# A change to a kernel

A Trainium2 kernel in Tile for eight cores. Each change is traced through the code before it is run; then its result is given, and at the end why.

## The inputs

From the reference program:

~~~python
kernel_name = 'mk_cond_seq_d1_seqx_r4_a1ac83'
~~~

The reference program's inputs, by name, type and shape, before any split over the cores:

~~~text
x: bfloat16 [8, 512, 256]
cond_1024: bfloat16 [8, 256]
L0_cond_ln1_w: bfloat16 [256]
L0_cond_ln1_b: bfloat16 [256]
L0_cond_ln2_w: bfloat16 [256]
L0_cond_ln2_b: bfloat16 [256]
L0_cond_wq: bfloat16 [256, 256]
L0_cond_bq: bfloat16 [256]
L0_cond_wk: bfloat16 [256, 256]
L0_cond_bk: bfloat16 [256]
L0_cond_wv: bfloat16 [256, 256]
L0_cond_bv: bfloat16 [256]
L0_cond_wo: bfloat16 [256, 256]
L0_cond_bo: bfloat16 [256]
L0_cond_wt_attn: bfloat16 [256, 512]
L0_cond_bt_attn: bfloat16 [512]
L0_cond_wt_ffn: bfloat16 [256, 512]
L0_cond_bt_ffn: bfloat16 [512]
L0_cond_w1: bfloat16 [256, 1024]
L0_cond_b1: bfloat16 [1024]
L0_cond_w2: bfloat16 [1024, 256]
L0_cond_b2: bfloat16 [256]
~~~

## The kernel

This version passes the check below.

~~~python
import numpy as np
from contextlib import ExitStack
from concourse import bass, mybir, masks
from concourse.libnrt import PhysicalAddress, logical_to_physical_core_id
from concourse.kernels.custom_comms.operand import get_peer_info
DT = mybir.dt
BF = DT.bfloat16
F32 = DT.float32
AF = mybir.ActivationFunctionType
OP = mybir.AluOpType
AX = mybir.AxisListType
ET = mybir.EngineType
P = "L0_cond_"
EPS = 1e-5
def input_shard_spec():
    return {
        "x": (("core_a", "core_b", "hbm"), None, None),
        "cond_1024": (("core_a", "core_b", "hbm"), None),
    }
def chip_cores(arm):
    base = arm.logical - arm.logical % 8
    return arm.logical % 8, [
        PhysicalAddress.from_phys(logical_to_physical_core_id(base + r, arm.node_id_4), node_id=arm.node_id_4)
        for r in range(8)
    ]
def kernel(tc, ins, outs):
    nc = tc.nc
    out = outs[0]
    W = {k[len(P):]: v for k, v in ins.items() if k.startswith(P)}
    with ExitStack() as es:
        const = es.enter_context(tc.sbuf_pool(name="const", bufs=1))
        work = es.enter_context(tc.sbuf_pool(name="work", bufs=2))
        ppool = es.enter_context(tc.sbuf_pool(name="ppool", bufs=14))
        pS = es.enter_context(tc.psum_pool(name="pS", bufs=2))
        pE = es.enter_context(tc.psum_pool(name="pE", bufs=3))
        pO = es.enter_context(tc.psum_pool(name="pO", bufs=1))
        every = const.tile([128, 8, 4, 256], BF, name="every")
        def row(ap, n):
            return ap[:].rearrange("(a b) -> a b", b=n)
        def wide(nm, c, d):
            t = const.tile([128, c, d], BF, name="w_" + nm)
            return t, W[nm][:, :].rearrange("(c p) d -> p c d", p=128)
        x = const.tile([128, 4, 256], BF, name="x")
        crows = const.tile([2, 128], BF, name="crows")
        rows = const.tile([8, 128], BF, name="rows")
        rows2 = const.tile([18, 128], BF, name="rows2")
        qkrows = const.tile([8, 128], BF, name="qkrows")
        b1rows = const.tile([8, 128], BF, name="b1rows")
        brow = const.tile([1, 256], BF, name="brow")
        b2b = const.tile([128, 256], BF, name="b2b")
        rowoff = {}
        for base, lst in ((2, (("ln1_w", 2), ("ln1_b", 2), ("bt_attn", 4))),
                          (10, (("ln2_w", 2), ("ln2_b", 2), ("bt_ffn", 4), ("b1", 8), ("bv", 2)))):
            for nm, k in lst:
                rowoff[nm] = (base, k)
                base += k
        def load_row(eng, nm):
            o, k = rowoff[nm]
            t, o = (rows, o - 2) if o < 10 else (rows2, o - 10)
            eng.dma_start(out=t[o:o + k, :], in_=row(W[nm], 128))
        def load_qk(eng, i, nm):
            eng.dma_start(
                out=qkrows[4 * i:4 * i + 4, :].rearrange("g (j e) -> g j e", e=32)[:, :, 1:17],
                in_=W[nm][:].rearrange("(g j e) -> g j e", g=4, e=16))
        wta, wta_d = wide("wt_attn", 2, 512)
        w_q, wq_d = wide("wq", 2, 256)
        w_k, wk_d = wide("wk", 2, 256)
        wv, wv_d = wide("wv", 2, 256)
        wo, wo_d = wide("wo", 2, 256)
        wtf, wtf_d = wide("wt_ffn", 2, 512)
        w1, w1_d = wide("w1", 2, 1024)
        w2, w2_d = wide("w2", 8, 256)
        dummy = const.tile([128, 512], BF, name="dummy")
        nc.vector.memset(dummy[:], 0.0)
        nc.vector.memset(qkrows[:], 0.0)
        epsc = const.tile([128, 1], F32, name="epsc")
        nc.vector.memset(epsc[:], EPS)
        xsrc = ins["x"][0, :, :].rearrange("(p t) d -> p t d", t=4)
        nc.sync.dma_start(out=x[:, 0:2, :], in_=xsrc[:, 0:2, :])
        nc.scalar.dma_start(out=x[:, 2:4, :], in_=xsrc[:, 2:4, :])
        nc.gpsimd.dma_start(out=w_k[:], in_=wk_d)
        nc.sync.dma_start(out=crows[:], in_=ins["cond_1024"][0, :].rearrange("(a b) -> a b", b=128))
        nc.scalar.dma_start(out=wta[:], in_=wta_d)
        load_row(nc.sync, "bt_attn")
        load_row(nc.sync, "ln1_w")
        load_row(nc.sync, "ln1_b")
        nc.gpsimd.dma_start(out=w_q[:], in_=wq_d)
        nc.scalar.preload_act_table_set("natural_log_exp_and_others")
        ident = const.tile([128, 128], BF, name="ident")
        masks.make_identity(nc, ident[:])
        load_qk(nc.gpsimd, 1, "bk")
        load_qk(nc.gpsimd, 0, "bq")
        kadd = const.tile([128, 4], F32, name="kadd")
        nc.gpsimd.memset(kadd[:], 0.0)
        for j in range(4):
            nc.gpsimd.memset(kadd[32 * j:32 * j + 1, :], 1.0)
        wqp = const.tile([128, 2, 16, 32], BF, name="wqp")
        wkp = const.tile([128, 2, 16, 32], BF, name="wkp")
        nc.vector.memset(wkp[:], 0.0)
        nc.vector.memset(wqp[:], 0.0)
        ones = const.tile([1, 128], BF, name="ones")
        nc.vector.memset(ones[:], 1.0)
        for c in range(2):
            nc.gpsimd.tensor_copy(wkp[:, c, :, 1:17], w_k[:, c, :].rearrange("p (h e) -> p h e", e=16))
        for c in range(2):
            nc.gpsimd.tensor_copy(wqp[:, c, :, 1:17], w_q[:, c, :].rearrange("p (h e) -> p h e", e=16))
        nms = []
        for i in range(4):
            t = const.tile([128, 4, 32], BF, name=f"nm{i}")
            nc.gpsimd.memset(t[:], 0.0)
            nms.append(t)
        vaug = const.tile([128, 4, 16, 17], BF, name="vaug")
        nc.gpsimd.memset(vaug[:, :, :, 16:17], 1.0)
        cc = es.enter_context(tc.collective(replica_groups=[list(range(8))], shared_outs=[every[:]], sems=4))
        nc.sync.dma_start(out=wv[:], in_=wv_d)
        for nm in ("bt_ffn", "ln2_w", "ln2_b", "bv", "b1"):
            load_row(nc.sync, nm)
        nc.sync.dma_start(out=wtf[:], in_=wtf_d)
        nc.sync.dma_start(out=wo[:], in_=wo_d)
        nc.sync.dma_start(out=brow[:], in_=row(W["bo"], 256))
        nc.sync.dma_start(out=w1[:], in_=w1_d)
        nc.sync.dma_start(out=w2[:], in_=w2_d)
        nc.sync.dma_start(out=b1rows[:], in_=row(W["b1"], 128))
        nc.sync.dma_start(out=b2b[:], in_=W["b2"][:].partition_broadcast(128))
        vec = const.tile([128, 28], F32, name="vec")
        vecb = const.tile([128, 28], BF, name="vecb")
        qkb = const.tile([128, 8], F32, name="qkb")
        def col(nm):
            o, k = rowoff[nm]
            return vec[:, o:o + k]
        def modvec_pe(wt, nm, ps=None):
            if ps is None:
                ps = pE.tile([128, 4], F32, name="ps_t" + nm, tag="E")
            for j in range(4):
                for c in range(2):
                    nc.tensor.matmul(ps[:, j:j + 1], wt[:, c, j * 128:(j + 1) * 128], vecb[:, c:c + 1], start=(c == 0), stop=(c == 1))
            return ps
        def modvec_dve(ps, btname, wname, bname, nm):
            u = const.tile([128, 4], F32, name="u" + nm)
            nc.vector.tensor_add(u[:], ps[:, 0:4], col(btname))
            A = const.tile([128, 2], F32, name="A" + nm)
            B = const.tile([128, 2], F32, name="B" + nm)
            nc.vector.scalar_tensor_tensor(A[:], u[:, 2:4], 1.0, col(wname), op0=OP.add, op1=OP.mult)
            nc.vector.scalar_tensor_tensor(B[:], u[:, 2:4], 1.0, col(bname), op0=OP.add, op1=OP.mult)
            nc.vector.tensor_add(B[:], B[:], u[:, 0:2])
            return A, B
        es.enter_context(tc.manual_schedule(engines={ET.PE, ET.Activation, ET.DVE}))
        OM = pO.tile([128, 512], F32, name="OM")
        def warm_e(n):
            for _ in range(n):
                ps = pE.tile([128, 512], F32, name="E", tag="E")
                nc.tensor.matmul(ps[:], dummy[:, 0:128], dummy[:], start=True, stop=True)
        def warm(n):
            for _ in range(n):
                S = pS.tile([128, 2, 512], F32, name="S", tag="S")
                nc.tensor.matmul(S[:, 0, :], dummy[:, 0:128], dummy[:], start=True, stop=True)
        z = const.tile([128, 4, 256], BF, name="z")
        st = const.tile([128, 4, 6], F32, name="st1")
        mv = const.tile([128, 4, 2], F32, name="mv1")
        rs = const.tile([128, 4], F32, name="rs1")
        warm(7)
        ps_c = pE.tile([128, 2], BF, name="ps_c", tag="E")
        nc.tensor.transpose(ps_c[:], crows[:, :], ident[0:2, 0:2])
        nc.scalar.copy(vecb[:, 0:2], ps_c[:])
        ps1 = modvec_pe(wta, "1")
        warm(2)
        ps_r = pE.tile([128, 8], BF, name="ps_r", tag="E")
        nc.tensor.transpose(ps_r[:], rows[:, :], ident[0:8, 0:8])
        warm(2)
        for t in range(4):
            nc.vector.bn_stats(st[:, t, :], x[:, t, :])
        for t in range(4):
            nc.vector.bn_aggr(mv[:, t, :], st[:, t, :])
        nc.scalar.activation(rs[:], mv[:, :, 1], AF.Ln, bias=epsc[:, 0:1])
        nc.scalar.activation(rs[:], rs[:], AF.Exp, scale=-0.5)
        nc.vector.tensor_copy(vec[:, 2:10], ps_r[:])
        A1, B1 = modvec_dve(ps1, "bt_attn", "ln1_w", "ln1_b", "1")
        for t in range(4):
            nc.vector.tensor_scalar(z[:, t, :], x[:, t, :], mv[:, t, 0:1], rs[:, t:t + 1], op0=OP.subtract, op1=OP.mult)
        ps_q = pE.tile([128, 512], BF, name="ps_q", tag="E")
        nc.tensor.transpose(ps_q[:, 0:8], qkrows[:, :], ident[0:8, 0:8])
        nc.scalar.copy(qkb[:, 0:4], ps_q[:, 0:4])
        xnT = const.tile([128, 2, 512], BF, name="xnT")
        zT = [pE.tile([128, 512], BF, name=f"zT{c}", tag="E") for c in range(2)]
        for t in range(4):
            for c in range(2):
                nc.tensor.transpose(zT[c][:, t * 128:(t + 1) * 128], z[:, t, c * 128:(c + 1) * 128], ident[:])
        nc.vector.tensor_scalar(xnT[:, 0, :], zT[0][:], A1[:, 0:1], B1[:, 0:1], op0=OP.mult, op1=OP.add)
        nc.scalar.activation(xnT[:, 1, :], zT[1][:], AF.Identity, bias=B1[:, 1:2], scale=A1[:, 1:2])
        nc.vector.tensor_add(qkb[:, 4:8], ps_q[:, 4:8], kadd[:])
        warm(3)
        qT = [const.tile([128, 512], BF, name=f"qT{i}") for i in range(4)]
        kT = [const.tile([128, 512], BF, name=f"kT{i}") for i in range(4)]
        def proj(which, hg, eng, t0=0, t1=4):
            wp, lst, off = (wqp, qT, 0) if which == "q" else (wkp, kT, 4)
            ts_ = slice(t0 * 128, t1 * 128)
            ps = pE.tile([128, 512], F32, name="ps_qk", tag="E")
            for c in range(2):
                nc.tensor.matmul(ps[:, ts_], wp[:, c, 4 * hg:4 * hg + 4, :].rearrange("p h e -> p (h e)"), xnT[:, c, ts_], start=(c == 0), stop=(c == 1))
            bias = qkb[:, off + hg:off + hg + 1]
            if eng == "v":
                nc.vector.tensor_scalar_add(lst[hg][:, ts_], ps[:, ts_], bias)
            else:
                nc.scalar.activation(lst[hg][:, ts_], ps[:, ts_], AF.Identity, bias=bias)
        def vproj(half):
            ps = pE.tile([128, 2, 256], F32, name="ps_v", tag="E")
            for i in range(2):
                kt = 2 * half + i
                for c in range(2):
                    nc.tensor.matmul(ps[:, i, :], xnT[:, c, kt * 128:(kt + 1) * 128], wv[:, c, :], start=(c == 0), stop=(c == 1))
            nc.scalar.copy(vaug[:, 2 * half:2 * half + 2, :, 0:16], ps[:].rearrange("p k (h e) -> p k h e", e=16))
        proj("k", 0, "a")
        proj("q", 0, "v", 0, 1)
        proj("k", 1, "a")
        proj("q", 1, "v", 0, 1)
        xb = const.tile([128, 4, 256], F32, name="xb")
        L = {}
        def late1():
            ps = OM[:, 0:9].bitcast(BF)
            nc.tensor.transpose(ps, rows2[:, :], ident[0:18, 0:18])
            nc.scalar.copy(vecb[:, 10:28], ps)
            nc.scalar.copy(vec[:, 10:28], ps)
        def late2():
            modvec_pe(wtf, "2", OM[:, 0:4])
        def late3():
            L["AB2"] = modvec_dve(OM[:, 0:4], "bt_ffn", "ln2_w", "ln2_b", "2")
            L["A2s"] = const.tile([128, 2], F32, name="A2s")
            nc.gpsimd.tensor_scalar_mul(L["A2s"][:], L["AB2"][0][:], 1.0 / 16)
        def late4():
            ps = OM[:, 0:256]
            o = rowoff["bv"][0]
            for c in range(2):
                nc.tensor.matmul(ps, vecb[:, o + c:o + c + 1].to_broadcast([128, 128]), wo[:, c, :], start=(c == 0), stop=False)
            nc.tensor.matmul(ps, ones[:, :], brow[:, :], start=False, stop=True)
            bob = const.tile([128, 256], F32, name="bob")
            nc.scalar.copy(bob[:], ps)
            for t in range(4):
                nc.gpsimd.tensor_add(xb[:, t, :], bob[:], x[:, t, :])
        x1 = const.tile([128, 4, 256], F32, name="x1")
        x1b = const.tile([128, 4, 256], F32, name="x1b")
        x2T = const.tile([128, 2, 512], BF, name="x2T")
        hT = const.tile([128, 8, 512], BF, name="hT")
        y = const.tile([128, 4, 256], BF, name="y")
        O = OM[:, 0:272].rearrange("p (h e) -> p h e", e=17)
        mT = OM[:, 272:400]
        Pb, Q2 = {}, {}
        flip = {}
        def pair(p):
            u = p // 2
            return u // 4, u % 4, 2 * ((p % 2) ^ flip[u])
        def s_pe(p):
            qt, hg, j0 = pair(p)
            S = pS.tile([128, 2, 512], F32, name="S", tag="S")
            for i in range(2):
                r = slice(32 * (j0 + i), 32 * (j0 + i) + 17)
                nc.tensor.matmul(S[:, i, :], qT[hg][r, qt * 128:(qt + 1) * 128], kT[hg][r, :], start=True, stop=True)
            return S
        def s_max(p, S):
            qt, hg, j0 = pair(p)
            nc.vector.tensor_reduce(nms[hg][:, j0:j0 + 2, 0], S[:], axis=AX.X, op=OP.max, negate=True)
        def shift(u):
            qt, hg = u // 4, u % 4
            nc.tensor.matmul(mT, nms[hg][:].rearrange("p j e -> p (j e)"), ident[:], start=True, stop=False)
            nc.tensor.matmul(mT, ident[:], qT[hg][:, qt * 128:(qt + 1) * 128], start=False, stop=True)
            q2 = work.tile([128, 128], BF, name="q2", bufs=4)
            nc.scalar.copy(q2[:], mT)
            Q2[u] = q2
        Et = {}
        def scoresT_pe(p, wide=False):
            qt, hg, j0 = pair(p)
            if wide:
                ps = pS.tile([128, 2, 4, 128], F32, name="Ew", tag="S")
                Et[p] = ps, [ps[:, i] for i in range(2)]
            else:
                Et[p] = None, [pE.tile([128, 4, 128], F32, name="E", tag="E")[:] for i in range(2)]
            for kt in range(4):
                for i in range(2):
                    r = slice(32 * (j0 + i), 32 * (j0 + i) + 17)
                    nc.tensor.matmul(Et[p][1][i][:, kt, :], kT[hg][r, kt * 128:(kt + 1) * 128], Q2[p // 2][r, :], start=True, stop=True)
        def scoresT_act(p):
            j0 = pair(p)[2]
            both, each = Et[p]
            if both is not None:
                Pt = work.tile([128, 2, 4, 128], BF, name="Pw")
                nc.scalar.activation(Pt[:], both[:], AF.Exp, scale=0.25)
                Pb[(p // 2, j0)], Pb[(p // 2, j0 + 1)] = Pt[:, 0], Pt[:, 1]
                return
            for i in range(2):
                Pt = ppool.tile([128, 4, 128], BF, name="Pt")
                nc.scalar.activation(Pt[:], each[i], AF.Exp, scale=0.25)
                Pb[(p // 2, j0 + i)] = Pt[:]
        def scoresT(p):
            scoresT_pe(p)
            scoresT_act(p)
        def av(u, js=range(4)):
            hg = u % 4
            for j in js:
                Pt = Pb[(u, j)]
                h = 4 * hg + j
                for kt in range(4):
                    nc.tensor.matmul(O[:, h, :], Pt[:, kt, :], vaug[:, kt, h, :], start=(kt == 0), stop=(kt == 3))
        on = const.tile([128, 4, 16, 16], BF, name="on")
        oT = const.tile([128, 4, 2, 128], BF, name="oT")
        z2 = const.tile([128, 4, 256], BF, name="z2")
        st2 = const.tile([128, 4, 6], F32, name="st2")
        mv2 = const.tile([128, 4, 2], F32, name="mv2")
        rs2 = const.tile([128, 4], F32, name="rs2")
        hsel = const.tile([8, 8, 128], BF, name="hsel")
        nc.gpsimd.tensor_copy(hsel[:], ident[0:8, 0:8].unsqueeze(2).to_broadcast([8, 8, 128]))
        def norm(t, h0=0, h1=16):
            rec = work.tile([128, h1 - h0], F32, name=f"rec{h1 - h0}")
            nc.vector.reciprocal(rec[:], O[:, h0:h1, 16])
            nc.vector.tensor_mul(on[:, t, h0:h1], O[:, h0:h1, 0:16], rec[:].unsqueeze(2).to_broadcast([128, h1 - h0, 16]))
        def oT_pe(ps, t0, t1):
            for t in range(t0, t1):
                o = on[:, t].rearrange("p h e -> p (h e)")
                for c in range(2):
                    nc.tensor.transpose(ps[:, t - t0, c, :], o[:, c * 128:(c + 1) * 128], ident[:])
        def oT_out(ps, t0, t1):
            nc.vector.tensor_copy(oT[:, t0:t1], ps)
        def wo_pe(ps, t0, t1):
            for t in range(t0, t1):
                for c in range(2):
                    nc.tensor.matmul(ps[:, t - t0, :], oT[:, t, c, :], wo[:, c, :], start=(c == 0), stop=(c == 1))
        def wo_out(ps, t0, t1):
            nc.vector.tensor_add(x1[:, t0:t1, :], ps, xb[:, t0:t1, :])
            for t in range(t0, t1):
                nc.vector.bn_stats(st2[:, t, :], x1[:, t, :])
            for t in range(t0, t1):
                nc.vector.bn_aggr(mv2[:, t, :], st2[:, t, :])
            nc.gpsimd.tensor_add(x1b[:, t0:t1, :], x1[:, t0:t1, :], b2b[:].unsqueeze(1).to_broadcast([128, t1 - t0, 256]))
        def rstd_act(t0, t1):
            nc.scalar.activation(rs2[:, t0:t1], mv2[:, t0:t1, 1], AF.Ln, bias=epsc[:, 0:1])
            nc.scalar.activation(rs2[:, t0:t1], rs2[:, t0:t1], AF.Exp, scale=-0.5)
        def rstd_dve(t):
            I32 = DT.int32
            v = work.tile([128, 1], F32, name="nv")
            g = work.tile([128, 1], F32, name="ng")
            w = work.tile([128, 1], F32, name="nw")
            nc.vector.tensor_scalar_add(v[:], mv2[:, t, 1:2], EPS)
            nc.vector.tensor_scalar(g[:].bitcast(I32), v[:].bitcast(I32), -0.5, float(0x5F3759DF), op0=OP.mult, op1=OP.add)
            for c, o in ((-3.0, g[:]), (-12.0, rs2[:, t:t + 1])):
                nc.vector.scalar_tensor_tensor(w[:], g[:], v[:, 0:1], g[:], op0=OP.mult, op1=OP.mult)
                nc.vector.scalar_tensor_tensor(o, w[:], c, g[:], op0=OP.add, op1=OP.mult)
        def z2_out(t0, t1):
            for t in range(t0, t1):
                nc.vector.tensor_scalar(z2[:, t, :], x1[:, t, :], mv2[:, t, 0:1], rs2[:, t:t + 1], op0=OP.subtract, op1=OP.mult)
        def z2T_pe(ps, t0, t1):
            for c in range(2):
                for t in range(t0, t1):
                    nc.tensor.transpose(ps[:, c, t - t0, :], z2[:, t, c * 128:(c + 1) * 128], ident[:])
        def z2T_out(ps, t0, t1, scaled=False):
            A2, B2 = L["AB2"]
            A2 = L["A2s"] if scaled else A2
            for c in range(2):
                nc.vector.tensor_scalar(x2T[:, c, t0 * 128:t1 * 128], ps[:, c].rearrange("p t q -> p (t q)"),
                                        A2[:, c:c + 1], B2[:, c:c + 1], op0=OP.mult, op1=OP.add)
        def w1_pe(ps, f, t0, t1, start=True, stop=True):
            for c in range(2):
                nc.tensor.matmul(ps, w1[:, c, f * 128:(f + 1) * 128], x2T[:, c, t0 * 128:t1 * 128], start=start and c == 0, stop=stop and c == 1)
        def gelu3(ps, f):
            o = rowoff["b1"][0] + f
            nc.scalar.activation(hT[:, f, 0:384], ps, AF.Gelu, bias=vec[:, o:o + 1])
        def w2_pe(ps, f, t, start, stop):
            nc.tensor.matmul(ps, hT[:, f, t * 128:(t + 1) * 128], w2[:, f, :], start=start, stop=stop)
        outv = out[:, :, :].rearrange("r (p t) d -> p r t d", t=4)
        def ship(i, t0, t1):
            for arm in tc.SwitchCoreId([ET.Pool, ET.SP], n=128):
                rank, pas = chip_cores(arm)
                masks_ = [None] + [get_peer_info(pas[r], pas[0]).peer_dma_mask for r in range(1, 8)]
                far = [r > 0 and bin(masks_[r]).count("1") < 16 for r in range(8)]
                if rank == 0:
                    if i == 0:
                        cc.wait_entry_barrier(synchronizes=[])
                    nc.sync.dma_start(out=outv[:, 0, t0:t1, :], in_=y[:, t0:t1, :])
                    for k in range(2):
                        rs_ = [r for r in range(1, 8) if far[r] == bool(k)]
                        inc = sum(bin(masks_[r]).count("1") for r in rs_)
                        if not rs_:
                            continue
                        runs = [[rs_[0], rs_[0] + 1]]
                        for r in rs_[1:]:
                            if r == runs[-1][1]:
                                runs[-1][1] += 1
                            else:
                                runs.append([r, r + 1])
                        cc.wait_inc(cc.sems[2 * i + k], inc, acquire=[every[:, a:b, t0:t1, :] for a, b in runs])
                        for a, b in runs:
                            nc.sync.dma_start(out=outv[:, a:b, t0:t1, :], in_=every[:, a:b, t0:t1, :])
                else:
                    p = get_peer_info(arm.pa, pas[0])
                    cc.remote_dma(every[:, rank, t0:t1, :], y[:, t0:t1, :], remote_sem=cc.sems[2 * i + far[rank]],
                                  pid=p.peer_pid, routing_id=p.peer_routing_id, dma_engine_mask=p.peer_dma_mask)
        plan = {}
        def at(t, fn, *a):
            plan.setdefault(t, []).append((fn, a))
        NP = 32
        LAG = 4
        at(0, proj, "k", 2, "a")
        at(0, proj, "q", 2, "a", 0, 1)
        at(1, proj, "k", 3, "a")
        at(1, proj, "q", 3, "a", 0, 1)
        at(2, vproj, 0)
        at(2, proj, "q", 0, "a", 1, 4)
        at(3, vproj, 1)
        at(3, proj, "q", 1, "a", 1, 4)
        at(1, late1)
        at(3, late2)
        at(4, late3)
        at(4, proj, "q", 2, "a", 1, 4)
        at(5, late4)
        at(6, proj, "q", 3, "a", 1, 4)
        for u in range(15):
            at(2 * u + LAG + 2, av, u)
        R = {}
        def sslot(shape, dt, nm):
            return pS.tile(shape, dt, name=nm, tag="S")
        def a1():
            R["oT"] = pE.tile([128, 3, 2, 128], BF, name="oT_ps", tag="E")
            oT_pe(R["oT"], 0, 3)
            oT_out(R["oT"][:], 0, 3)
        for t in range(NP):
            if t % 2 == 1 and t >= 3:
                shift(t // 2 - 1)
            if t % 8 == 5 and t > 8:
                norm(t // 8 - 1)
            if t % 2 == 0:
                flip[t // 2] = 1 - pair(t - LAG)[2] // 2 if t >= LAG else 0
            S = s_pe(t)
            if t >= LAG:
                scoresT(t - LAG)
            s_max(t, S)
            for fn, a in plan.pop(t, []):
                fn(*a)
        scoresT_pe(28)
        scoresT_pe(29, True)
        scoresT_act(28)
        a1()
        shift(15)
        scoresT_act(29)
        scoresT_pe(30)
        av(13)
        scoresT_act(30)
        scoresT_pe(31, True)
        R["wo"] = sslot([128, 3, 256], F32, "wo_ps")
        wo_pe(R["wo"], 0, 3)
        wo_out(R["wo"][:], 0, 3)
        av(14)
        norm(3, 0, 12)
        scoresT_act(31)
        rstd_act(0, 3)
        j0 = pair(30)[2]
        av(15, (j0, j0 + 1))
        av(15, (2 - j0, 3 - j0))
        norm(3, 12, 16)
        warm_e(2)
        ps = pE.tile([128, 1, 2, 128], BF, name="oT_ps3", tag="E")
        oT_pe(ps, 3, 4)
        oT_out(ps[:], 3, 4)
        z2_out(0, 3)
        OW = OM[:, 0:256].rearrange("p (t d) -> p t d", t=1)
        wo_pe(OW, 3, 4)
        wo_out(OW, 3, 4)
        R["z2"] = sslot([128, 2, 3, 128], BF, "z2_ps")
        z2T_pe(R["z2"], 0, 3)
        z2T_out(R["z2"], 0, 3)
        hp = {}
        def h_s():
            f = len(hp)
            ps = sslot([128, 2, 512], F32, "h_ps2")
            hp[f], hp[f + 1] = ps[:, 0, 0:384], ps[:, 1, 0:384]
        def h_e():
            hp[len(hp)] = pE.tile([128, 512], F32, name="h_ps", tag="E")[:, 0:384]
        def w1g(f):
            w1_pe(hp[f], f, 0, 3)
            gelu3(hp[f], f)
        h_s()
        w1g(0)
        w1g(1)
        h_s()
        w1g(2)
        w1g(3)
        rstd_dve(3)
        z2_out(3, 4)
        h_e()
        w1g(4)
        OZ = OM[:, 0:128].bitcast(BF).rearrange("p (c t q) -> p c t q", c=2, t=1)
        h_e()
        w1g(5)
        z2T_pe(OZ, 3, 4)
        z2T_out(OZ, 3, 4, True)
        h_e()
        w1g(6)
        h_e()
        w1g(7)
        yp = sslot([128, 3, 256], F32, "y_ps")
        for f in range(4):
            for t in range(3):
                w2_pe(yp[:, t, :], f, t, f == 0 and t != 1, False)
        hq = []
        for g in range(2):
            ps = pE.tile([128, 4, 128], F32, name="h_ps", tag="E")
            nc.tensor.matmul(ps[:], b1rows[:, :], hsel[:, 4 * g:4 * g + 4, :], start=True, stop=False)
            for f in range(4):
                w1_pe(ps[:, f, :], 4 * g + f, 3, 4, start=False, stop=(f == 3))
            nc.scalar.activation(hT[:, 4 * g:4 * g + 4, 384:512], ps[:], AF.Gelu)
        for f in range(4, 8):
            for t in range(3):
                w2_pe(yp[:, t, :], f, t, False, f == 7 and t != 0)
        nc.vector.tensor_add(y[:, 0:3, :], yp[:], x1b[:, 0:3, :])
        ship(0, 0, 3)
        yq = OM[:, 0:256]
        for f in range(8):
            w2_pe(yq, f, 3, f == 0, f == 7)
        nc.vector.tensor_add(y[:, 3, :], yq, x1b[:, 3, :])
        ship(1, 3, 4)
~~~

## The check

Each version is built for the chip and then run in the instruction-level simulator with its race detector on. The run must end, and the outputs must be finite and agree with the reference within bounds. A version can fail by a data race, a semaphore race, a deadlock, NaN or inf, wrong values, a read of memory that it has not written, or a refusal by the build. The simulator fills memory that was never written with NaN and refuses most reads of bytes that still belong to an earlier tile. Tile gives a tile its slot at its first write; tiles of one tag take their slots in the order in which the code first writes them, while other ready work may be reordered; a deadlock over slots is found when the kernel is built.

## Change 1, to the kernel above

~~~diff
--- before.py
+++ after.py
@@ -34,6 +34,7 @@
         pS = es.enter_context(tc.psum_pool(name="pS", bufs=2))
         pE = es.enter_context(tc.psum_pool(name="pE", bufs=3))
         pO = es.enter_context(tc.psum_pool(name="pO", bufs=1))
+        es.enter_context(tc.manual_schedule())
         every = const.tile([128, 8, 4, 256], BF, name="every")
         def row(ap, n):
             return ap[:].rearrange("(a b) -> a b", b=n)
@@ -78,6 +79,8 @@
         xsrc = ins["x"][0, :, :].rearrange("(p t) d -> p t d", t=4)
         nc.sync.dma_start(out=x[:, 0:2, :], in_=xsrc[:, 0:2, :])
         nc.scalar.dma_start(out=x[:, 2:4, :], in_=xsrc[:, 2:4, :])
+        ident = const.tile([128, 128], BF, name="ident")
+        masks.make_identity(nc, ident[:])
         nc.gpsimd.dma_start(out=w_k[:], in_=wk_d)
         nc.sync.dma_start(out=crows[:], in_=ins["cond_1024"][0, :].rearrange("(a b) -> a b", b=128))
         nc.scalar.dma_start(out=wta[:], in_=wta_d)
@@ -86,8 +89,6 @@
         load_row(nc.sync, "ln1_b")
         nc.gpsimd.dma_start(out=w_q[:], in_=wq_d)
         nc.scalar.preload_act_table_set("natural_log_exp_and_others")
-        ident = const.tile([128, 128], BF, name="ident")
-        masks.make_identity(nc, ident[:])
         load_qk(nc.gpsimd, 1, "bk")
         load_qk(nc.gpsimd, 0, "bq")
         kadd = const.tile([128, 4], F32, name="kadd")
@@ -135,21 +136,21 @@
                 for c in range(2):
                     nc.tensor.matmul(ps[:, j:j + 1], wt[:, c, j * 128:(j + 1) * 128], vecb[:, c:c + 1], start=(c == 0), stop=(c == 1))
             return ps
-        def modvec_dve(ps, btname, wname, bname, nm):
+        def modvec_dve(ps, btname, wname, bname, nm, between=lambda: None):
             u = const.tile([128, 4], F32, name="u" + nm)
             nc.vector.tensor_add(u[:], ps[:, 0:4], col(btname))
+            between()
             A = const.tile([128, 2], F32, name="A" + nm)
             B = const.tile([128, 2], F32, name="B" + nm)
             nc.vector.scalar_tensor_tensor(A[:], u[:, 2:4], 1.0, col(wname), op0=OP.add, op1=OP.mult)
             nc.vector.scalar_tensor_tensor(B[:], u[:, 2:4], 1.0, col(bname), op0=OP.add, op1=OP.mult)
             nc.vector.tensor_add(B[:], B[:], u[:, 0:2])
             return A, B
-        es.enter_context(tc.manual_schedule(engines={ET.PE, ET.Activation, ET.DVE}))
         OM = pO.tile([128, 512], F32, name="OM")
-        def warm_e(n):
+        def warm_s(n):
+            ps = pS.tile([128, 2, 512], F32, name="S", tag="S")
             for _ in range(n):
-                ps = pE.tile([128, 512], F32, name="E", tag="E")
-                nc.tensor.matmul(ps[:], dummy[:, 0:128], dummy[:], start=True, stop=True)
+                nc.tensor.matmul(ps[:, 0, :], dummy[:, 0:128], dummy[:], start=True, stop=True)
         def warm(n):
             for _ in range(n):
                 S = pS.tile([128, 2, 512], F32, name="S", tag="S")
@@ -158,28 +159,30 @@
         st = const.tile([128, 4, 6], F32, name="st1")
         mv = const.tile([128, 4, 2], F32, name="mv1")
         rs = const.tile([128, 4], F32, name="rs1")
+        for t in range(4):
+            nc.vector.bn_stats(st[:, t, :], x[:, t, :])
+        for t in range(4):
+            nc.vector.bn_aggr(mv[:, t, :], st[:, t, :])
         warm(7)
         ps_c = pE.tile([128, 2], BF, name="ps_c", tag="E")
         nc.tensor.transpose(ps_c[:], crows[:, :], ident[0:2, 0:2])
         nc.scalar.copy(vecb[:, 0:2], ps_c[:])
+        nc.scalar.activation(rs[:], mv[:, :, 1], AF.Ln, bias=epsc[:, 0:1])
+        nc.scalar.activation(rs[:], rs[:], AF.Exp, scale=-0.5)
         ps1 = modvec_pe(wta, "1")
         warm(2)
         ps_r = pE.tile([128, 8], BF, name="ps_r", tag="E")
         nc.tensor.transpose(ps_r[:], rows[:, :], ident[0:8, 0:8])
-        warm(2)
-        for t in range(4):
-            nc.vector.bn_stats(st[:, t, :], x[:, t, :])
-        for t in range(4):
-            nc.vector.bn_aggr(mv[:, t, :], st[:, t, :])
-        nc.scalar.activation(rs[:], mv[:, :, 1], AF.Ln, bias=epsc[:, 0:1])
-        nc.scalar.activation(rs[:], rs[:], AF.Exp, scale=-0.5)
+        def zt(t):
+            nc.vector.tensor_scalar(z[:, t, :], x[:, t, :], mv[:, t, 0:1], rs[:, t:t + 1], op0=OP.subtract, op1=OP.mult)
+        zt(0)
+        zt(1)
         nc.vector.tensor_copy(vec[:, 2:10], ps_r[:])
-        A1, B1 = modvec_dve(ps1, "bt_attn", "ln1_w", "ln1_b", "1")
-        for t in range(4):
-            nc.vector.tensor_scalar(z[:, t, :], x[:, t, :], mv[:, t, 0:1], rs[:, t:t + 1], op0=OP.subtract, op1=OP.mult)
-        ps_q = pE.tile([128, 512], BF, name="ps_q", tag="E")
-        nc.tensor.transpose(ps_q[:, 0:8], qkrows[:, :], ident[0:8, 0:8])
-        nc.scalar.copy(qkb[:, 0:4], ps_q[:, 0:4])
+        zt(2)
+        A1, B1 = modvec_dve(ps1, "bt_attn", "ln1_w", "ln1_b", "1", lambda: zt(3))
+        ps_q = pS.tile([128, 8], BF, name="ps_q", tag="S")
+        nc.tensor.transpose(ps_q[:], qkrows[:, :], ident[0:8, 0:8])
+        nc.scalar.copy(qkb[:], ps_q[:])
         xnT = const.tile([128, 2, 512], BF, name="xnT")
         zT = [pE.tile([128, 512], BF, name=f"zT{c}", tag="E") for c in range(2)]
         for t in range(4):
@@ -187,7 +190,7 @@
                 nc.tensor.transpose(zT[c][:, t * 128:(t + 1) * 128], z[:, t, c * 128:(c + 1) * 128], ident[:])
         nc.vector.tensor_scalar(xnT[:, 0, :], zT[0][:], A1[:, 0:1], B1[:, 0:1], op0=OP.mult, op1=OP.add)
         nc.scalar.activation(xnT[:, 1, :], zT[1][:], AF.Identity, bias=B1[:, 1:2], scale=A1[:, 1:2])
-        nc.vector.tensor_add(qkb[:, 4:8], ps_q[:, 4:8], kadd[:])
+        nc.gpsimd.tensor_add(qkb[:, 4:8], qkb[:, 4:8], kadd[:])
         warm(3)
         qT = [const.tile([128, 512], BF, name=f"qT{i}") for i in range(4)]
         kT = [const.tile([128, 512], BF, name=f"kT{i}") for i in range(4)]
@@ -198,10 +201,11 @@
             for c in range(2):
                 nc.tensor.matmul(ps[:, ts_], wp[:, c, 4 * hg:4 * hg + 4, :].rearrange("p h e -> p (h e)"), xnT[:, c, ts_], start=(c == 0), stop=(c == 1))
             bias = qkb[:, off + hg:off + hg + 1]
-            if eng == "v":
-                nc.vector.tensor_scalar_add(lst[hg][:, ts_], ps[:, ts_], bias)
-            else:
-                nc.scalar.activation(lst[hg][:, ts_], ps[:, ts_], AF.Identity, bias=bias)
+            half = (t0 * 128 + 256) if eng == "b" else (t1 if eng == "a" else t0) * 128
+            if half > t0 * 128:
+                nc.scalar.activation(lst[hg][:, t0 * 128:half], ps[:, t0 * 128:half], AF.Identity, bias=bias)
+            if half < t1 * 128:
+                nc.vector.tensor_scalar_add(lst[hg][:, half:t1 * 128], ps[:, half:t1 * 128], bias)
         def vproj(half):
             ps = pE.tile([128, 2, 256], F32, name="ps_v", tag="E")
             for i in range(2):
@@ -209,10 +213,10 @@
                 for c in range(2):
                     nc.tensor.matmul(ps[:, i, :], xnT[:, c, kt * 128:(kt + 1) * 128], wv[:, c, :], start=(c == 0), stop=(c == 1))
             nc.scalar.copy(vaug[:, 2 * half:2 * half + 2, :, 0:16], ps[:].rearrange("p k (h e) -> p k h e", e=16))
-        proj("k", 0, "a")
         proj("q", 0, "v", 0, 1)
+        proj("k", 0, "b")
+        proj("q", 1, "v", 0, 1)
         proj("k", 1, "a")
-        proj("q", 1, "v", 0, 1)
         xb = const.tile([128, 4, 256], F32, name="xb")
         L = {}
         def late1():
@@ -316,8 +320,11 @@
                 o = on[:, t].rearrange("p h e -> p (h e)")
                 for c in range(2):
                     nc.tensor.transpose(ps[:, t - t0, c, :], o[:, c * 128:(c + 1) * 128], ident[:])
-        def oT_out(ps, t0, t1):
-            nc.vector.tensor_copy(oT[:, t0:t1], ps)
+        def oT_out(ps, t0, t1, act=False):
+            if act:
+                nc.scalar.copy(oT[:, t0:t1], ps)
+            else:
+                nc.vector.tensor_copy(oT[:, t0:t1], ps)
         def wo_pe(ps, t0, t1):
             for t in range(t0, t1):
                 for c in range(2):
@@ -410,20 +417,32 @@
         at(4, proj, "q", 2, "a", 1, 4)
         at(5, late4)
         at(6, proj, "q", 3, "a", 1, 4)
-        for u in range(15):
-            at(2 * u + LAG + 2, av, u)
         R = {}
         def sslot(shape, dt, nm):
             return pS.tile(shape, dt, name=nm, tag="S")
-        def a1():
-            R["oT"] = pE.tile([128, 3, 2, 128], BF, name="oT_ps", tag="E")
-            oT_pe(R["oT"], 0, 3)
-            oT_out(R["oT"][:], 0, 3)
+        def eslot(shape, dt, nm):
+            return pE.tile(shape, dt, name=nm, tag="E")
+        def p1(t):
+            ps = eslot([128, 1, 2, 128], BF, "oT_ps")
+            oT_pe(ps, t, t + 1)
+            oT_out(ps[:], t, t + 1, True)
+        def p2(t):
+            R[t] = eslot([128, 1, 256], F32, "wo_ps")
+            wo_pe(R[t], t, t + 1)
+        def p3(t):
+            wo_out(R[t][:], t, t + 1)
+        for u in range(13):
+            at(2 * u + 1 + LAG + 2, av, u)
+        for t in range(3):
+            at(8 * t + 13, norm, t)
+            at(8 * t + 15, p1, t)
+        for t in range(2):
+            at(8 * t + 16, p2, t)
+            at(8 * t + 17, p3, t)
+            at(8 * t + 19, rstd_act, t, t + 1)
         for t in range(NP):
             if t % 2 == 1 and t >= 3:
                 shift(t // 2 - 1)
-            if t % 8 == 5 and t > 8:
-                norm(t // 8 - 1)
             if t % 2 == 0:
                 flip[t // 2] = 1 - pair(t - LAG)[2] // 2 if t >= LAG else 0
             S = s_pe(t)
@@ -432,85 +451,86 @@
             s_max(t, S)
             for fn, a in plan.pop(t, []):
                 fn(*a)
+        assert not plan
         scoresT_pe(28)
         scoresT_pe(29, True)
         scoresT_act(28)
-        a1()
+        p2(2)
         shift(15)
         scoresT_act(29)
-        scoresT_pe(30)
+        z2_out(0, 2)
+        p3(2)
         av(13)
+        scoresT_pe(30, True)
         scoresT_act(30)
-        scoresT_pe(31, True)
-        R["wo"] = sslot([128, 3, 256], F32, "wo_ps")
-        wo_pe(R["wo"], 0, 3)
-        wo_out(R["wo"][:], 0, 3)
+        R["z2"] = eslot([128, 2, 3, 128], BF, "z2_ps")
+        z2T_pe(R["z2"], 0, 2)
+        scoresT_pe(31)
+        rstd_act(2, 3)
+        scoresT_act(31)
+        z2_out(2, 3)
+        z2T_pe(R["z2"][:, :, 2:3], 2, 3)
+        z2T_out(R["z2"], 0, 3)
         av(14)
         norm(3, 0, 12)
-        scoresT_act(31)
-        rstd_act(0, 3)
         j0 = pair(30)[2]
         av(15, (j0, j0 + 1))
+        warm_s(2)
         av(15, (2 - j0, 3 - j0))
         norm(3, 12, 16)
-        warm_e(2)
-        ps = pE.tile([128, 1, 2, 128], BF, name="oT_ps3", tag="E")
-        oT_pe(ps, 3, 4)
-        oT_out(ps[:], 3, 4)
-        z2_out(0, 3)
+        OB = OM[:, 0:128].bitcast(BF).rearrange("p (t c q) -> p t c q", t=1, c=2)
         OW = OM[:, 0:256].rearrange("p (t d) -> p t d", t=1)
-        wo_pe(OW, 3, 4)
-        wo_out(OW, 3, 4)
-        R["z2"] = sslot([128, 2, 3, 128], BF, "z2_ps")
-        z2T_pe(R["z2"], 0, 3)
-        z2T_out(R["z2"], 0, 3)
+        OZ = OM[:, 0:128].bitcast(BF).rearrange("p (c t q) -> p c t q", c=2, t=1)
         hp = {}
         def h_s():
             f = len(hp)
             ps = sslot([128, 2, 512], F32, "h_ps2")
             hp[f], hp[f + 1] = ps[:, 0, 0:384], ps[:, 1, 0:384]
         def h_e():
-            hp[len(hp)] = pE.tile([128, 512], F32, name="h_ps", tag="E")[:, 0:384]
+            hp[len(hp)] = eslot([128, 512], F32, "h_ps")[:, 0:384]
         def w1g(f):
             w1_pe(hp[f], f, 0, 3)
             gelu3(hp[f], f)
         h_s()
         w1g(0)
+        oT_pe(OB, 3, 4)
+        oT_out(OB, 3, 4)
         w1g(1)
-        h_s()
-        w1g(2)
-        w1g(3)
+        wo_pe(OW, 3, 4)
+        wo_out(OW, 3, 4)
         rstd_dve(3)
         z2_out(3, 4)
         h_e()
+        w1g(2)
+        h_e()
+        w1g(3)
+        h_e()
         w1g(4)
-        OZ = OM[:, 0:128].bitcast(BF).rearrange("p (c t q) -> p c t q", c=2, t=1)
-        h_e()
+        h_s()
         w1g(5)
+        w1g(6)
         z2T_pe(OZ, 3, 4)
         z2T_out(OZ, 3, 4, True)
         h_e()
-        w1g(6)
-        h_e()
         w1g(7)
-        yp = sslot([128, 3, 256], F32, "y_ps")
-        for f in range(4):
-            for t in range(3):
-                w2_pe(yp[:, t, :], f, t, f == 0 and t != 1, False)
-        hq = []
+        yp = sslot([128, 2, 256], F32, "y_ps")
+        for f in range(5):
+            for t in range(2):
+                w2_pe(yp[:, t, :], f, t, f == 0 and t == 0, False)
         for g in range(2):
-            ps = pE.tile([128, 4, 128], F32, name="h_ps", tag="E")
+            ps = eslot([128, 4, 128], F32, "h_ps")
             nc.tensor.matmul(ps[:], b1rows[:, :], hsel[:, 4 * g:4 * g + 4, :], start=True, stop=False)
             for f in range(4):
                 w1_pe(ps[:, f, :], 4 * g + f, 3, 4, start=False, stop=(f == 3))
             nc.scalar.activation(hT[:, 4 * g:4 * g + 4, 384:512], ps[:], AF.Gelu)
-        for f in range(4, 8):
-            for t in range(3):
-                w2_pe(yp[:, t, :], f, t, False, f == 7 and t != 0)
-        nc.vector.tensor_add(y[:, 0:3, :], yp[:], x1b[:, 0:3, :])
-        ship(0, 0, 3)
-        yq = OM[:, 0:256]
-        for f in range(8):
-            w2_pe(yq, f, 3, f == 0, f == 7)
-        nc.vector.tensor_add(y[:, 3, :], yq, x1b[:, 3, :])
-        ship(1, 3, 4)
+        for f in range(5, 8):
+            for t in range(2):
+                w2_pe(yp[:, t, :], f, t, False, f == 7 and t == 1)
+        nc.vector.tensor_add(y[:, 0:2, :], yp[:], x1b[:, 0:2, :])
+        ship(0, 0, 2)
+        for t in (2, 3):
+            ps = eslot([128, 256], F32, "y_ps")
+            for f in range(8):
+                w2_pe(ps[:], f, t, f == 0, f == 7)
+            nc.vector.tensor_add(y[:, t, :], ps[:], x1b[:, t, :])
+        ship(1, 2, 4)
~~~

### Trace

1. The diff, hunk by hunk.
- `tc.manual_schedule()` now covers every engine from the top, so Pool and SP are included.
- `make_identity` moves ahead of the Pool weight DMAs.
- `modvec_dve` gains `between`; `warm_e` (tag E) becomes `warm_s` (tag S).
- `bn_stats`, `Ln`/`Exp` and `zt` are reordered; `ps_q` moves to tag S; `qkb` is copied whole by ScalarE, then a Pool add of `kadd` follows.
- `proj` gains split mode "b"; the first four projections change order.
- `oT_out` may run on ScalarE.
- The plan gets `p1`/`p2`/`p3` per query tile; `av(u)` moves from step 2u+6 to 2u+7.
- The tail is reordered over S, E and OM; `yp` becomes two tiles, and `ship` carries 2+2 instead of 3+1.

2. Does fixed order on Pool and SP close a cycle? Besides the collective's own instructions, Pool runs identity, `w_k`, `w_q`, `load_qk`, memsets, the `wkp`/`wqp` copies, the `qkb` add, `hsel`, then late3, late4 and the `x1b` adds. The early ones wait only on DMAs and on DVE memsets, which DVE issues before any `bn_stats`. The `qkb` add waits on `nc.scalar.copy(qkb[:], ps_q[:])`, and that needs `qkrows` and `ident`, both earlier on Pool. SP issues loads from DRAM until `ship`. The edges all point backwards in the text. The `SwitchCoreId` bodies keep their own code, and what the builder does inside them under the wider schedule is not printed.

3. The prologue, tag E with 3 slots: `ps_c`, `ps1`, `ps_r`, `zT0`, `zT1`. `zT0` needs `ps_c` released by the ACT copy, which comes first on ACT. `zT1` needs `ps_r` released by the `vec` copy, which DVE issues before the `u` add that frees `ps1`. DVE runs stats, zt(0), zt(1), the `vec` copy, zt(2), the `u` add, zt(3). The zts need `rs`, and ACT makes `rs` after `vecb` without needing PE's transposes of `z`. PE's first `zT1` write waits on the `vec` copy, which waits on nothing later on PE. `vec[:, 2:10]` is written before `col("bt_attn")` is read. No cycle.

4. `qkb`: are columns 4:8 read without `kadd`? The write order is ACT copy of 0:8, Pool add in place on 4:8, then the `bias` reads in `proj`. Tile orders the three accesses of the one tile. Both Pool operands are fp32 in SBUF, so Pool touches no PSUM. `ps_q[:]` is [128,8] bf16, fully written by the transpose.

5. `proj` modes by number. "v",0,1: half=0, DVE takes 0:128. "b",0,4: half=256, ACT takes 0:256 and DVE 256:512. "a",0,4: half=512, ACT takes all. "a",1,4: half=512, ACT takes 128:512. Every column is written once. Could ACT and DVE collide on one bank in "b"? The Trainium skill's PSUM page says even two reads of one bank and quadrant collide. Both read the same tile `ps`, and Tile serialises two engines on a bank within a tensor. The collision is ordered away.

6. Plan keys. av(0) at 7, av(6) at 19, av(12) at 31. norm at 13, 21, 29; each key already holds av(3), av(7), av(11), appended earlier, so norm follows. p1 at 15, 23, 31, p2 at 16, 24, p3 at 17, 25, rstd at 19, 27. All keys are below 32, so `assert not plan` holds. av(4) at 15 overwrites O only after norm(0) in text, a tracked WAR. late4 leaves OM at step 5, before av(0).

7. `ppool` with 14 slots: before av(u) at step 2u+7, pairs up to 2u+3 are written, 4u+8 tiles, of which 4u are consumed: 8 live. One more step makes 10 at most when the releasing av is already issued. In the tail pairs 26, 27, 28 and 31 give 8. `Pw` has two users, pairs 29 and 30, on `bufs=2`.

8. Tag E in the loop: step 16 writes two E tiles, then `R[0]`. Step 17's two E tiles take the slots of step 16's, freed by its exps. Step 18's first needs either a slot freed by step 17's exps or that of `R[0]`, read by p3 at step 17 on DVE. The p3 wait is PE work of step 16. At 15 `oT_ps` is freed by the ACT copy issued there. Order holds for trips 23 to 25 alike.

9. Tail, tag E: after `oT_ps` of step 31 come E28a, E28b, `R[2]` (the oT slot), `z2` (E28a's slot, exp 28 issued), E31a (E28b's), E31b (`R[2]`'s, freed by p3(2)), then h2, h3, h4, h7, the two g tiles, and two `y_ps`. E31b waits on DVE p3(2), which waits on p2(2), earlier on PE. `z2` stays live across scoresT_pe(31): z2_out(2,3) waits on rstd_act(2,3), which sits on ACT before exp 31. h2 needs z2T_out, whose three t-blocks are all transposed earlier. No cycle.

10. Tail, tag S: Ew29, Ew30, the warm tile, h0/h1, h5/h6, `yp`. Each reuses a slot whose exp or gelu precedes it on ACT. `hp` indices: 0,1 then 2,3,4 then 5,6 then 7, as `len(hp)` gives.

11. OM at the end: OB 0:128 fp32 viewed as 256 bf16, t=1, c=2, q=128. It overwrites O after both norm(3) parts; OW follows the oT_out read; OZ follows wo_out. All are one tile, so the dependencies are tracked. `oT_out(OB)` runs on DVE, legal for bf16 reads. After the first Gelu no Ln or Exp is issued; row 3 uses `rstd_dve`, and scaled 1/16 matches its 16r.

12. `yp` [128,2,256] fp32 is 2048 bytes, one bank. Start only at f=0,t=0: by the skill's PSUM page this clears the whole bank's bits, so t=1's first write overwrites, then adds. f runs 0..4 then 5..7, all eight, and gelu f≤4 is issued before. The `y_ps` tiles for t=2,3 are each a single group; hT 256:384 comes from gelu3, 384:512 from g.

13. `ship(0,0,2)` and `ship(1,2,4)` cover 0..3 disjointly; y[:,0:2] is written by the first add, 2 and 3 by the loop. Semaphores stay 2i+k, indices 0..3, with `inc` counted from masks independent of size. Peers and rank 0 use the same slices.

14. Weighing: no uncovered read, slot cycle, or unordered pair was found. The riskiest new access is `R["z2"]` held through scoresT_pe(31) in three E slots, closed by p3(2) freeing `R[2]` ahead of it. What remains is the wider manual schedule around the collective, where no printed line shows a failure. The forecast is a pass.

Verdict before the run: it passes the check (chance of passing: 80 in 100).

### Result

The version passed the check.

## Why change 1 passed

A near version read memory that it had not written, or went out of bounds:

~~~text
concourse.bass_interp.WorkerFailure: Worker process crashed during simulation: 1 (exit code 1), 2 (exit code 1), 3 (exit code 1), 4 (exit code 1), 5 (exit code 1), 6 (exit code 1), 7 (exit code 1), 8 (exit code 1)
Worker 1 raised RuntimeError: Attempt to read data for psum tensor z2_ps_1284 (id: 132) accessed memory that's potentially conflicting with
- E_1219 (line 279, id: 127)
(The other workers' errors are in this exception's `raised`, and on stderr.)
~~~

From that version to this one:

~~~diff
--- before.py
+++ after.py
@@ -470,5 +470,5 @@
         scoresT_act(31)
         z2_out(2, 3)
-        z2T_pe(R["z2"], 2, 3)
+        z2T_pe(R["z2"][:, :, 2:3], 2, 3)
         z2T_out(R["z2"], 0, 3)
         av(14)
~~~

The place that could most easily break is the third block of `R["z2"]`. `z2T_pe` writes `ps[:, c, t - t0, :]`, so its index counts from `t0`, not from the start of the tile. The first call, `z2T_pe(R["z2"], 0, 2)`, fills blocks 0 and 1. The second runs with t0 = 2 and t = 2, so its index is 0. The line `z2T_pe(R["z2"][:, :, 2:3], 2, 3)` passes a view whose block 0 is block 2 of the tile. `z2T_out(R["z2"], 0, 3)` then reads three written blocks for each c.

The near version passes the whole tile. Its second call overwrites block 0 with row tile 2 and leaves block 2 unwritten, while `z2T_out` still reads all three. The message names that read: `z2_ps_1284` overlaps `E_1219`, an earlier tile of the tag. By the slot count it is likely the first tile of `scoresT_pe(28)`.

The rule comes from the check and the message: bytes a tile has not written still belong to the previous one. The index arithmetic is in the code. Slots, one-bank accumulation in `yp` and the plan order hold on recount.

On a chip. No chip run of this version is shown, and a pass in the simulator leaves that open.

The trace in hindsight. The forecast was right, but the deciding place was closed without its arithmetic. Step 9 says the three blocks "are all transposed earlier", which is true only through the slice `[:, :, 2:3]`; `t - t0` was never evaluated, and step 14 ranks slot release as the main risk.
Step 7: "10 at most" is too high: after av(u) the next step has 6 live and the one after 8. "pairs 26, 27, 28 and 31 give 8" is wrong: `av(13)` reads pairs 26 and 27 before pair 31's exp, which then brings the count to 4, after a tail peak of 6.
Step 10: "Each reuses a slot whose exp or gelu precedes it" is false: pairs 29 and 30 take slots freed by `s_max` on DVE, and h5/h6 takes the warm tile's.
The pass settles the doubt left in steps 2 and 14 about the wider schedule.

To carry over. When a change splits one call that fills a PSUM tile into several, evaluate the helper's relative index, here `t - t0`, for each call and check that the written blocks cover what the later read takes.
